# A change to a kernel

A Trainium2 kernel in raw Bass for eight cores. Each change is traced through the code before it is run; then its result is given, and at the end why.

## The inputs

The reference program's inputs, by name, type and shape, before any split over the cores:

~~~text
L0_attn_hidden_states: float32 [8, 512, 128]
L0_attn_Wq: float32 [128, 128]
L0_attn_Wk: float32 [128, 128]
L0_attn_Wv: float32 [128, 128]
L0_attn_Wb: float32 [128, 4]
L0_attn_conv_w_q: float32 [128, 4]
L0_attn_conv_w_k: float32 [128, 4]
L0_attn_conv_w_v: float32 [128, 4]
L0_attn_fir_short_w: float32 [4, 32, 5]
L0_attn_fir_long_w: float32 [4, 32, 64]
L0_attn_mlp_w1: float32 [144, 128]
L0_attn_mlp_b1: float32 [128]
L0_attn_mlp_w2: float32 [128, 4]
L0_attn_mlp_b2: float32 [4]
L0_attn_logit_temp: float32 [1]
L0_attn_conv_res_logit: float32 [4]
L0_attn_rms_w: float32 [32]
L0_attn_Wo: float32 [128, 128]
L0_ffn_W_r: float32 [128, 128]
L0_ffn_W_k: float32 [128, 128]
L0_ffn_W_v: float32 [128, 128]
L0_ffn_mu_r: float32 [128]
L0_ffn_mu_k: float32 [128]
L1_attn_in_proj_w: float32 [512, 128]
L1_attn_conv1d_w: float32 [256, 1, 4]
L1_attn_conv1d_bias: float32 [256]
L1_attn_x_proj_w: float32 [96, 256]
L1_attn_dt_proj_w: float32 [256, 64]
L1_attn_dt_proj_b: float32 [256]
L1_attn_A_log: float32 [256, 16]
L1_attn_D: float32 [256]
L1_attn_conv1db_w: float32 [256, 1, 4]
L1_attn_conv1db_bias: float32 [256]
L1_attn_x_projb_w: float32 [96, 256]
L1_attn_dt_projb_w: float32 [256, 64]
L1_attn_dt_projb_b: float32 [256]
L1_attn_A_b_log: float32 [256, 16]
L1_attn_D_b: float32 [256]
L1_attn_out_proj_w: float32 [128, 256]
L1_attn_fft_conv_w: float32 [512, 512, 5]
L1_attn_fft_conv_b: float32 [512]
L1_ffn_integration_weight: float32 [128]
L1_ffn_mu: float32 [128]
L1_ffn_router_w1: float32 [128, 32]
L1_ffn_router_b1: float32 [32]
L1_ffn_router_w2: float32 [32, 8]
L1_ffn_router_b2: float32 [8]
L1_ffn_halt_w1: float32 [128, 32]
L1_ffn_halt_b1: float32 [32]
L1_ffn_halt_w2: float32 [32, 1]
L1_ffn_halt_b2: float32 [1]
L1_ffn_expert_w1: float32 [8, 256, 64]
L1_ffn_expert_b1: float32 [8, 64]
L1_ffn_expert_w2: float32 [8, 64, 384]
L1_ffn_expert_b2: float32 [8, 384]
L1_ffn_shared_w1: float32 [256, 64]
L1_ffn_shared_b1: float32 [64]
L1_ffn_shared_w2: float32 [64, 384]
L1_ffn_shared_b2: float32 [384]
L1_ffn_shared_weight: float32 []
L1_ffn_refine_w1: float32 [128, 256]
L1_ffn_refine_b1: float32 [256]
L1_ffn_refine_w2: float32 [256, 128]
L1_ffn_refine_b2: float32 [128]
~~~

## The kernel

This version passes the check below. Parts that the changes do not touch are left out, as marked.

~~~python
import concourse.bass as bass
from concourse import mybir
from contextlib import ExitStack
import numpy as np
F32 = mybir.dt.float32
BF16 = mybir.dt.bfloat16
ALU = mybir.AluOpType
ACT = mybir.ActivationFunctionType
AXX = mybir.AxisListType.X
B, L, D = 8, 512, 128
H, DK, CH = 4, 32, 32
NCH = L // CH
FIR_S, FIR_L = 5, 64
NS = 16
NT = L // 128
TAPS = 5
NF = L // 2 + 3
NC = NF + 4
NE, HE = 8, 64
# ... lines 20 to 26 stand in the diff
def shape_tables():
    p = np.arange(128)
    blk = (p[:, None] // 32 == p[None, :] // 32).astype(np.float32)
    i, j = p[:, None] % 32, np.arange(32)[None, :]
    t = {"ident": np.eye(128), "ones_mean": np.full((128, 128), 1 / 128), "head_ones": blk, "head_mean": blk / 32,
         "ident_st": (i == j)}
    for s in (1, 2, 4, 8):
        off = ((i // (2 * s) == j // (2 * s)) & (i // s % 2 == 1) & (j // s % 2 == 0)).astype(np.float32)
        t[f"level{s}"] = off + (i == j) if s > 1 else -off.reshape(4, 32, 32).transpose(0, 2, 1).reshape(128, 32)
    t["row_low"], t["row_high"] = (p % 32 < 16), (p % 32 >= 16)
    t["causal_st"], t["strict_st"] = (i <= j), (i < j)
    sel = np.zeros((128, 4, 16))
    for s in range(4):
        for h in range(4):
            sel[32 * h:32 * h + 32, s, 4 * s + h] = 1 / 32
    t["stat_sel"] = sel.reshape(128, 64)
    prob = np.zeros((128, 4, 128))
    for h in range(4):
        for k in range(4):
            prob[4 * h + k, k, 32 * h:32 * h + 32] = 1
    t["prob_sel"] = prob.reshape(128, 512)
    t["floor"] = np.tile(np.array([0.08, 0.08, 0, 0]), (128, 4))
    t["dec"] = np.tile(np.arange(8, 0, -1.0), (128, 1))
    wsel = np.zeros((128, 2, 128))
# ... lines 51 to 53 left out
def dft_tables():
    k = np.arange(L)
    a = 2 * np.pi * ((k[:, None] * k[None]) % L) / L
    time = np.stack([np.cos(a), np.sin(a)])[:, :, :NF].reshape(2, NT, 128, NF).transpose(2, 0, 1, 3)
# ... lines 58 to 88 left out
EARLY = ((0, 4), (1, 6))
REPS = ((73, 74), (76, 77), (78, 79), (81, 82), (10, 11), (12, 13), (14, 15), (16, 17))
MOVES = tuple(f"out{i}" for i in range(4)) + tuple(f"in{i}" for i in range(len(REPS)))
MARKS = ("du", "values", "tap_weights", "identities", "tap_products", "tap_sums", "near_taps", "short_taps", "delta", "taps_done",
         "hidden", "halted", "halts", "masks", "routes", "weights")
class Sems(dict):
    def __init__(self, nc, stack, stage):
        self.nc, self.stack, self.stage = nc, stack, stage
    def __missing__(self, name):
        self[name] = self.stack.enter_context(self.nc.semaphore(f"{self.stage}_{name}"))
        return self[name]
class StageSems(dict):
    def __init__(self, pool):
        self.pool = pool
    def __missing__(self, name):
        self[name] = self.pool[len(self)]
        return self[name]
# ... lines 106 to 109 left out
def linker(eng, sem):
    n = [0]
    def link(ins):
        n[0] += 1
        ins.then_inc(sem, 1)
        eng.wait_ge(sem, n[0])
    return link
class Mem:
    def __init__(self, nc, ctx):
        sb = lambda n, s, d=F32: ctx.enter_context(nc.sbuf_tensor(n, s, d))
        self.w = sb("weights", [128, WCOLS])
        self.t = sb("tables", [128, TCOLS])
        self.sel = sb("selectors", [128, 16, 128], BF16)
        self.eye = sb("identities", [128, 160], BF16)
        self.fir_groups, self.v_taps = 0, 0
        self.a_rep = sb("decay_rates", [128, 64])
        self.inv = sb("dft_chan_inv", [128, 4, 512])
        self.mixw = sb("token_mix_w", [128, 4, 128])
        self.small = sb("small", [128, 128])
        self.inp_basis = sb("inp_basis", [128, 256])
        self.ones = sb("ones_mean", [128, 128])[:, :]
        self.x = sb("x", [128, L])
        self.hp = sb("h_padded", [128, PAD + L])
        self.work = sb("work", [128, 83, L])
        self.xd, self.hd = self.work[:, 80, :], self.work[:, 81, :]
        self.qkvw = self.work[:, 73:76, :].rearrange("p q (j n) -> p q j n", j=4)
        self.rows = nc.dram_tensor("scan_rows", (4, 128, 2 * L), F32)
        self.dft = self.work[:, DWORK:DWORK + 5, :].rearrange("p a n -> p (a n)")[:, 0:2 * NT * NF].rearrange("p (a t n) -> p a t n", a=2, t=NT)
        self.fw = self.work[:, DWORK + 5:DWORK + 25, :].rearrange("p (t k) n -> p t k n", t=TAPS)
        self.combos = self.work[:, DWORK + 25:DWORK + 34, :].rearrange("p a n -> p (a n)")[:, 0:16 * NC].rearrange("p (q k n) -> p q k n", q=4, k=4)
        self.loads = Sems(nc, ctx, "loaded")
        self.stores = Sems(nc, ctx, "stored")
        self.moved, self.marks = Sems(nc, ctx, "moved"), Sems(nc, ctx, "mark")
        for names, group in ((LOADS, self.loads), (range(2), self.stores), (MOVES, self.moved), (MARKS, self.marks)):
            for name in names:
                group[name]
        self.ps = [ctx.enter_context(nc.psum_tensor(f"ps{i}", [128, 512], F32)) for i in range(8)]
# ... lines 147 to 157 left out
class Half:
    def __init__(self, m, h):
        self.m, self.h_no, self.L, self.NT = m, h, L // 2, NT // 2
        self.cols = slice(self.L * h, self.L * h + self.L)
        self.ones, self.small, self.sel, self.W, self.T = m.ones, m.small, m.sel, m.W, m.T
        self.xd, self.hd = m.xd[:, self.cols], m.hd[:, self.cols]
        self.ps = [m.ps[4 * h + i % 4][:, 0:self.L] for i in range(8)]
# ... lines 165 to 168 left out
def emit(eng, parts):
    due = [(next(p, None), i, p) for i, p in enumerate(parts)]
    due = [x for x in due if x[0] is not None]
    while due:
        _, i, p = due.pop(due.index(min(due, key=lambda x: x[:2])))
        t = next(p, None)
        if t is not None:
            due.append((t, i, p))
class Stream:
    def __init__(self, *stages, pace=1.0):
        self.stages, self.pace = stages, pace
        self.engines = [e for e in COMPUTE if any(e in progs for _, (_, progs) in stages)]
    def program(self, engine, eng, sems, met):
        for i, (start, (_, progs)) in enumerate(self.stages):
            if i and engine in self.engines:
                yield start
                eng.drain().then_inc(met, 1)
                eng.wait_ge(met, i * len(self.engines))
                if isinstance(sems[i], StageSems):
                    eng.drain()
                if isinstance(sems[i - 1], StageSems) and engine == "gpsimd":
                    eng.sem_clear(sems[i - 1].numbers())
            elif i and engine in progs:
                yield start
                eng.wait_ge(met, i * len(self.engines))
                if isinstance(sems[i], StageSems):
                    eng.drain()
            if engine in progs:
                for t in progs[engine](eng, sems[i]):
                    yield start + self.pace * t
# ... lines 199 to 205 stand in the diff
    with ExitStack() as st:
        sems = [stage_sems(nc, st, x, STAGE_SEMS) for x in streams]
        mets = [st.enter_context(nc.semaphore(f"stage_met_{i}")) for i in range(len(streams))]
        with nc.Block() as block:
            for engine, open_ in (("sync", block.sync), ("tensor", block.tensor), ("vector", block.vector),
                                  ("scalar", block.scalar), ("gpsimd", block.gpsimd)):
                if any(engine in progs for x in streams for _, (_, progs) in x.stages):
                    open_(lambda eng, engine=engine: emit(eng, [x.program(engine, eng, sems[i], mets[i]) for i, x in enumerate(streams)]))
        nums = [x.num for group in sems for S in group for x in (S.pool if isinstance(S, StageSems) else S.values())] + [x.num for x in mets]
        nc.gpsimd.sem_clear(range(min(nums), max(nums) + 1))
        nc.all_engine_barrier()
def ln_tensor(nc, pe, S, m, x, scr, banks, loaded=0):
    yield 0
    if loaded:
        pe.wait_ge(m.loads["x"], 16)
        pe.wait_ge(S["zeros"], 1)
    nc.tensor.matmul(m.ps[banks[0]][:, :], m.ones, x, start=True, stop=True).then_inc(S["ln_mean"], 1)
    yield 3
    pe.wait_ge(S["ln_squared"], 1)
    nc.tensor.matmul(m.ps[banks[1]][:, :], m.ones, m.s(scr[1]), start=True, stop=True).then_inc(S["ln_var"], 1)
    yield 8
def ln_vector(nc, v, S, m, x, h, scr, banks):
    yield 1
# ... lines 229 to 263 left out
def load_taps(sp, m, d, first, end):
    src = d["fw"].rearrange("p (t k n) -> p t k n", t=TAPS, k=4)
    sp.dma_start(m.fw[:, first:end, :, :], src[:, first:end, :, :]).then_inc(m.loads["taps_fft"], 16)
# ... lines 267 to 274 left out
def constants(nc, m):
    prep, sm = prep_of(m), m.small
    AT = 45
    def vector(v, S):
        yield AT + 44
# ... lines 280 to 288 left out
        yield AT + 62
# ... lines 290 to 299 left out
        yield AT + 143
# ... lines 301 to 308 left out
    def scalar(a, S):
        yield AT + 1
        a.wait_ge(S["projected"], 1)
        nc.scalar.activation(m.inp_basis[:, :], m.ps[7][:, 0:256], ACT.Copy)
        yield AT + 52
# ... lines 314 to 318 left out
        yield AT + 139
# ... lines 320 to 322 left out
        yield AT + 159
        a.wait_ge(S["decay_rows"], 1)
        nc.scalar.activation(m.a_rep[:, :], m.ps[7][:, 256:320], ACT.Copy)
    def tensor(pe, S):
        yield AT
# ... lines 328 to 332 left out
        yield AT + 146
# ... lines 334 to 360 left out
SHIFTS, REACH = 4, 60
# ... lines 362 to 407 left out
def stream_stat(nc, m, what, s, first=0, end=L, start=False, stop=False):
    bank, row, src = {"mean": (MEAN_PS, 0, streams_of(m)[s]), "sq": (SQ_PS, 32, m.s(STREAM_SQ[s])), "abs": (ABS_PS, 64, m.s(STREAM_ABS[s]))}[what]
    return nc.tensor.matmul(m.ps[bank][row:row + 16, first:end], m.T("stat_sel")[:, 16 * s:16 * s + 16], src[:, first:end], start=start, stop=stop)
def hidden(nc, m, h, first=0, end=L):
    return nc.tensor.matmul(m.ps[HID_PS[h]][:, first:end], m.W("W1x"), m.h[:, first:end], start=(first == 0), stop=False)
def st_over_chunks(mask):
    return mask.unsqueeze(1).to_broadcast([128, NCH, 32])
def l0_inputs(nc, m, d):
    vs = m.work[:, VS:VS + 2, :].rearrange("p a n -> p (a n)")[:, 64:64 + L]
    def sync(sp, S):
# ... lines 418 to 421 left out
        for q in range(4):
            for j in range(SHIFTS):
                first = 64 - REACH - j
                sp.dma_start(shifted_values(m)[32 * j:32 * j + 32, q, :], padded[32 * q:32 * q + 32, first:first + REACH + L]).then_inc(m.loads["shifted"], 16)
        sp.wait_ge(m.marks["delta"], 1)
# ... lines 427 to 435 left out
    def tensor(pe, S):
        yield 0
        yield from ln_tensor(nc, pe, S, m, m.x[:, :], (0, 1, 2), (0, 1), loaded=16)
# ... lines 439 to 454 left out
    def scalar(a, S):
        yield 0
        yield from ln_scalar(nc, a, S, m, (0, 1, 2), (0, 1))
# ... lines 458 to 524 left out
def l0_delta(nc, m):
# ... lines 526 to 548 left out
    def tensor(pe, S):
# ... lines 550 to 623 left out
        for s, first in ((0, True), (3, False)):
            for what in ("mean", "sq"):
                stream_stat(nc, m, what, s, start=first)
# ... lines 627 to 640 left out
        for s, first in ((0, True), (3, False)):
            stream_stat(nc, m, "abs", s, start=first)
# ... lines 643 to 667 left out
    def vector(v, S):
# ... lines 669 to 726 left out
        nc.vector.transpose(m.s(DELTA), m.s(AU)).then_inc(m.marks["delta"], 1)
# ... lines 728 to 809 left out
    return "delta", {"tensor": tensor, "vector": vector, "scalar": scalar, "gpsimd": gpsimd}
def l0_gate(nc, m):
# ... lines 812 to 886 left out
    def vector(v, S):
# ... lines 888 to 911 left out
        for k in range(1, 4):
# ... lines 913 to 915 left out
            add = nc.vector.tensor_tensor(m.s(O), m.s(O), m.s(T2), ALU.add)
# ... lines 917 to 927 left out
def l0_ffn(nc, m):
    R, K, K2 = 3, 4, 5
    def tensor(pe, S):
        yield 0
        yield from ln_tensor(nc, pe, S, m, m.x[:, :], (0, 1, 2), (0, 1))
        pe.wait_ge(S["h_ready"], 1)
        for i in range(2):
            nc.tensor.matmul(m.ps[2 + i][:, :], m.mixw[:, 2 * i, :], m.h, start=True, stop=False)
            nc.tensor.matmul(m.ps[2 + i][:, :], m.mixw[:, 2 * i + 1, :], m.hp[:, PAD - 1:PAD - 1 + L], start=False, stop=True).then_inc(S["rk"], 1)
        yield 16
        pe.wait_ge(S["k_act"], 1)
        nc.tensor.matmul(m.ps[4][:, :], m.W("Wvf"), m.s(K2), start=True, stop=True).then_inc(S["kv"], 1)
    def scalar(a, S):
        yield 0
        yield from ln_scalar(nc, a, S, m, (0, 1, 2), (0, 1))
        yield 11
        a.wait_ge(S["rk"], 1)
        nc.scalar.activation(m.s(R), m.ps[2][:, :], ACT.Tanh, scale=0.5).then_inc(S["r"], 1)
        a.wait_ge(S["rk"], 2)
        nc.scalar.activation(m.s(K), m.ps[3][:, :], ACT.Relu).then_inc(S["relu"], 1)
    def vector(v, S):
        yield 0
        yield from ln_vector(nc, v, S, m, m.x[:, :], m.h, (0, 1, 2), (0, 1))
        yield 15
        v.wait_ge(S["relu"], 1)
        nc.vector.tensor_tensor(m.s(K2), m.s(K), m.s(K), ALU.mult).then_inc(S["k_act"], 1)
        yield 17
        v.wait_ge(S["kv"], 1)
        v.wait_ge(S["r"], 1)
        nc.vector.scalar_tensor_tensor(m.s(R), m.s(R), 1.0, m.ps[4][:, :], ALU.add, ALU.mult).then_inc(S["rv"], 1)
        v.wait_ge(S["rv"], 1)
        nc.vector.scalar_tensor_tensor(m.x[:, :], m.s(R), 0.5, m.x[:, :], ALU.mult, ALU.add)
    return "ffn", {"tensor": tensor, "vector": vector, "scalar": scalar}
C_PC = 3
C_ZS, C_ROWS = 8, 10
C_X1 = (4, 5, 6, 7)
SKIP = 29
C_XT, C_XP, C_T = 18, 20, 23
C_ACC = 33
C_CREP, C_H, C_DBU, C_HC = 0, (4, 5, 31, 80), (22, 75, 6, 7), 23
C_XC = (18, 19, 20, 21)
C_YQ, C_U = 35, 35
YW = NC + 4
def channel_spectra(m):
    return m.work[:, C_YQ:C_YQ + 3, :].rearrange("p a n -> p (a n)")[:, 0:4 * YW].rearrange("p (k n) -> p k n", k=4)
C_TH = (2, 32)
ROW_ORDER = [2 * e + k for k in range(2) for e in range(2)]
def load_rows(sp, m, q):
    i, b, buf = ROW_ORDER[q // 4], q % 4, q % len(REPS)
    at = C_ROWS + 2 * i
    src = m.work[32 * b:32 * b + 32, at:at + 2, :].rearrange("p a n -> p (a n)") if q < 4 else m.rows[i, 32 * b:32 * b + 32, :]
    pair = m.work[:, REPS[buf][0]:REPS[buf][1] + 1, :].rearrange("p a n -> p (a n)")
    for r in range(4):
        sp.dma_start(pair[32 * r:32 * r + 32, :], src).then_inc(m.moved[f"in{buf}"], 16)
delta_of = lambda m, i: m.s(C_ROWS + 2 * i)
du_of = lambda m, i: m.s(C_ROWS + 2 * i + 1)
CONV_Q = {"odd": ((3, 4), (0, 1, 2)), "even": ((0, 1, 2), (3, 4))}
UNIT_PS = (6, 7)
def conv_products(m, o, part):
    yq, col = channel_spectra(m), slice(128 * o, 128 * o + 128)
    near = lambda q, k: m.combos[:, q - 1, k, :] if q else yq[:, k, 2:2 + NC]
    return [(m.fw[:, (2, 1, 0, 3, 4)[q], k, col], near(q, k)) for k in range(4) for q in CONV_Q[part][k // 2]]
def row_parts(nc, m, e):
    pc = m.work[0:32, C_PC, :].bitcast(BF16).rearrange("p (e n) -> p e n", e=2)[:, e, :]
    below = lambda q: m.work[32 * q:32 * q + 32, C_PC, :].bitcast(BF16).rearrange("p (e n) -> p e n", e=2)[:, e, :]
    full, rest, mid = x_dbl_of(m, e)[0:32, :], m.mixw[0:32, :, :].rearrange("p a n -> p (a n)"), m.inp_basis[0:32, :].bitcast(BF16)
# ... lines 994 to 1000 left out
def l1_inputs(nc, m):
# ... lines 1002 to 1006 left out
    def near(r):
        y = yq[:, 2 * r:2 * r + 2, :]
        return [(m.combos[:, q, 2 * r:2 * r + 2, :], y[:, :, 2 + off:2 + off + NC], y[:, :, 2 - off:2 - off + NC], op)
                for q, (off, op) in enumerate([(o, op) for op in (ALU.add, ALU.subtract) for o in (1, 2)])]
    def tensor(pe, S):
        yield 0
        yield from ln_tensor(nc, pe, S, m, m.x[:, :], (0, 1, 2), (0, 1))
# ... lines 1014 to 1025 left out
        pe.wait_ge(S["xt_sb"], 2)
        def spectrum(i):
            if i >= 2:
                pe.wait_ge(S["spectra"], i - 1)
            for t in range(NT):
                last = nc.tensor.matmul(m.ps[DFT_PS[i]][:, 0:NF], xt4[:, t, 128 * (i % 2):128 * (i % 2) + 128], m.dft[:, i // 2, t, :],
                                        start=(t == 0), stop=(t == NT - 1))
            last.then_inc(S["dft"], 1)
        def x_dbl(e):
            for k in range(2):
                pe.wait_ge(S["x1"], 2 * e + k + 1)
                last = nc.tensor.matmul(m.ps[XDBL_PS[e]][:, :], m.W("xproj")[:, 256 * e + 128 * k:256 * e + 128 * k + 128], m.s(C_X1[2 * e + k]),
                                        start=(k == 0), stop=(k == 1))
            last.then_inc(S["xdbl"], 1)
        def dt(e):
            pe.wait_ge(S["xd"], e + 1)
            for i in (2 * e, 2 * e + 1):
                nc.tensor.matmul(m.ps[DT_PS[i]][:, :], m.W("dtproj")[:, 128 * i:128 * i + 128], x_dbl_of(m, e), start=True, stop=True).then_inc(S["dt"], 1)
        spectrum(0)
        x_dbl(0)
        spectrum(1)
        pe.wait_ge(S["xz_used"], 4)
        dt(0)
        x_dbl(1)
        dt(1)
        spectrum(2)
        spectrum(3)
        pe.wait_ge(S["near0"], 1)
        pe.wait_ge(S["spectra"], 4)
        pe.wait_ge(S["delta"], 2)
        for unit, end in EARLY:
            ps = conv_products(m, 0, ("odd", "even")[unit])
            for j in range(end):
                nc.tensor.matmul(m.ps[UNIT_PS[unit]][:, 0:NC], ps[j][0], ps[j][1], start=(j == 0), stop=False)
    def scalar(a, S):
        yield 0
        yield from ln_scalar(nc, a, S, m, (0, 1, 2), (0, 1))
        for k in range(2):
            yield 9 + k
            a.wait_ge(S["xz"], k + 1)
            nc.scalar.activation(xp[:, k, 4:4 + L], m.ps[XZ_PS[k]][:, :], ACT.Copy).then_inc(S["xz_used"], 1)
        for k in range(2):
            a.wait_ge(S["xz"], k + 3)
            nc.scalar.activation(m.s(C_ZS + k), m.ps[XZ_PS[2 + k]][:, :], ACT.Silu).then_inc(S["xz_used"], 1)
        yield 14
        def x1(i):
            a.wait_ge(S["conv"], i + 1)
            nc.scalar.activation(m.s(C_X1[i]), m.s(C_T + i), ACT.Silu).then_inc(S["x1"], 1)
        def spectrum(i):
            a.wait_ge(S["dft"], i + 1)
            nc.scalar.activation(yq[:, i, 2:2 + NF], m.ps[DFT_PS[i]][:, 0:NF], ACT.Copy, scale=(0.5, -0.5)[i // 2]).then_inc(S["spectra"], 1)
        def x_dbl(e):
            a.wait_ge(S["xdbl"], e + 1)
            nc.scalar.activation(x_dbl_of(m, e), m.ps[XDBL_PS[e]][:, :], ACT.Copy).then_inc(S["xd"], 1)
        def softplus(i):
            a.wait_ge(S["sp_in"], i + 1)
            nc.scalar.activation(m.s(C_T + i), m.s(C_T + i), ACT.Exp).then_inc(S["sp_exp"], 1)
            a.wait_ge(S["sp_exp"], i + 1)
            nc.scalar.activation(m.s(C_T + i), m.s(C_T + i), ACT.Ln, bias=m.small[:, 122:123]).then_inc(S["sp_ln"], 1)
        x1(0)
        a.wait_ge(S["xt"], 1)
# ... lines 1087 to 1102 left out
        for k in range(2):
            for e, out in enumerate((C_ACC + k, SKIP + k)):
                nc.scalar.activation(m.s(out), m.s(C_X1[2 * e + k]), ACT.Copy, scale=m.W("Dp")[:, 2 * e + k:2 * e + k + 1]).then_inc(S["skip"], 1)
    def vector(v, S):
# ... lines 1107 to 1112 left out
        yield from ln_vector(nc, v, S, m, m.x[:, :], m.h, (0, 1, 2), (0, 1))
# ... lines 1114 to 1127 left out
        def delta_du(i):
            v.wait_ge(S["sp_ln"], i + 1)
            nc.vector.scalar_tensor_tensor(delta_of(m, i), m.ps[DT_PS[i]][:, :], m.W("dtb")[:, i:i + 1], m.s(C_T + i), ALU.add, ALU.max).then_inc(S["delta"], 1)
            v.wait_ge(S["delta"], i + 1)
# ... lines 1132 to 1151 left out
    def sync(sp, S):
        def store(i):
            sp.wait_ge(m.marks["du"], i + 1)
            sp.dma_start(m.rows[i, :, :].rearrange("p (a n) -> p a n", a=2), m.work[:, C_ROWS + 2 * i:C_ROWS + 2 * i + 2, :]).then_inc(m.moved[f"out{i}"], 16)
        yield 40
        sp.wait_ge(m.marks["du"], 1)
        for q in range(4):
            load_rows(sp, m, q)
        yield 43
        for i in range(1, 4):
            store(i)
    def gpsimd(g, S):
        yield 0
        link = linker(g, S["pool_chain"])
        link(nc.gpsimd.memset(yq[:, :, 0:2], 0.0))
        link(nc.gpsimd.memset(yq[:, :, YW - 2:YW], 0.0))
        g.wait_ge(S["xd"], 1)
        for step in row_parts(nc, m, 0):
            link(step)
        for r in range(2):
            g.wait_ge(S["spectra"], 2 * r + 2)
            y = yq[:, 2 * r:2 * r + 2, :]
            mirror, ends = y[:, :, 2 + NF:6 + NF], y[:, :, 6:2:-1]
            link(nc.gpsimd.tensor_copy(mirror, ends) if r == 0 else nc.gpsimd.tensor_scalar(mirror, ends, -1.0, None, ALU.mult))
            for out, a, b, op in near(r):
                last = nc.gpsimd.tensor_tensor(out, a, b, op)
# ... lines 1178 to 1183 stand in the diff
    xc = lambda o: m.s(C_XC[o])
    sq = xc
    HALF = L // 2 + 1
    DA_PS, B_PS, C_PS, SUM_PS, OUT_PS, POWER_PS = (0, 1), (2, 3), 4, 5, 6, 7
    TILE_COUNT, GROUP = 64, 4
    GROUPS = TILE_COUNT // GROUP
    PHASES = [(k, e) for k in range(2) for e in range(2)]
    def tile_of(i):
        ph, ng, b = i // 16, i % 16 // 4, i % 4
        k, e = PHASES[ph]
        return k, e, ng, b
    rep_no = lambda i: 4 * (i // 16) + i % 4
    last_tile = lambda q: 16 * (q // 4) + 12 + q % 4
    pair_of = lambda i: REPS[rep_no(i) % len(REPS)]
    loaded = lambda i: (m.moved[f"in{rep_no(i) % len(REPS)}"], 64 * (rep_no(i) // len(REPS) + 1))
    hs = [m.s(i) for i in C_H]
    hc = lambda i: m.s(C_HC + i % 8)
    h_of, dbu_of = (lambda i: hs[i % len(hs)]), (lambda i: m.s(C_DBU[i % 4]))
    da_of = lambda i: m.ps[DA_PS[i % 2]]
    units = ([("conv", o, part) for o in range(4) for part in ("odd", "even")]
             + [("chan", t, 0) for t in range(NT)] + [("time", j, part) for j in range(4) for part in ("odd", "even")])
    CONV, CHAN, TIME = 0, 8, 12
    width = {"conv": NC, "chan": L, "time": HALF}
    bank = lambda i: m.ps[UNIT_PS[i % 2]]
    def products(i):
        kind, a, b = units[i]
        if kind == "conv":
            return conv_products(m, a, b)
# ... lines 1212 to 1214 left out
        odd = b == "odd"
        col = 128 * c + 256 * (r != odd)
        return [(u[:, t, col:col + 128], m.dft[:, int(odd), t, 0:HALF]) for t in range(NT)]
    cut = lambda unit, size: [(unit, j, min(j + size, len(products(unit)))) for j in range(0, len(products(unit)), size)]
    order = [(unit, end, len(products(unit))) for unit, end in EARLY]
    order += [x for i in range(CONV + len(EARLY), CHAN) for x in cut(i, 5)]
# ... lines 1221 to 1230 left out
    def operands(unit, first, end):
        kind = units[unit][0]
        free = [("leave", unit - 2)] if first == 0 and unit >= 2 else []
        return free + {"conv": [], "chan": [("xc", end - 1)], "time": [("leave", CHAN + end - 1)]}[kind]
    ROW_PARTS_AT = (0, 1, 2, 3, 4, 5)
    LAGS = {"join": 2, "xc": 2, "rates": 2, "leave": 0, "unit": 0, "stats": 1}
    def plan():
# ... lines 1238 to 1243 left out
        after = {("leave", u_): [("unit", u_)] for u_ in range(len(units))}
# ... lines 1245 to 1259 left out
        at = {engine: [] for engine in ("pieces", "scalar", "pool", "vector", "tensor")}
        for i in range(TILE_COUNT):
            ready = lambda what: all(ended.get(x, i) + LAGS.get(x[0], 0) < i for x in what)
            pieces = []
            while todo and spent + cost(todo[0]) / 2 <= total * min(1, (i + 1) / SPECTRAL_END) and ready(operands(*todo[0])):
# ... lines 1265 to 1267 left out
                if closes(x):
                    ended[("unit", x[0])] = i
            at["pieces"].append(pieces)
            slack = min(slack + 0.45, 0.9)
            for engine, queues, room in (("scalar", scalar, 1.0 - 0.6 * c_copied(i)), ("pool", pool, 0.01 if slack > -1.0 else 0.0), ("vector", vector, 1.0), ("tensor", tensor, 1.0)):
                now = []
                for queue in queues:
                    while queue and ready(after[queue[0]]):
                        need = takes[queue[0][0]] + 0.22 * (queue[0][0] == "leave" and units[queue[0][1]][0] == "chan")
                        if need > room and engine != "pool" or room <= 0:
                            break
                        room -= need
                        if engine == "pool":
# ... lines 1281 to 1283 left out
                at[engine].append(now)
# ... lines 1285 to 1299 left out
    def tensor(pe, S):
        yield 0
        def b_rows(g):
            _, e, ng, _ = tile_of(GROUP * g)
# ... lines 1304 to 1308 left out
        def c_rows(g):
            _, e, ng, _ = tile_of(GROUP * g)
            if g:
                pe.wait_ge(S["c_sb"], g)
            nc.tensor.matmul(m.ps[C_PS][:, :], m.sel[0:96, 4 + ng, :], pc[0:96, e, :], start=True, stop=True).then_inc(S["c_rows"], 1)
        def skip(k):
            pe.wait_ge(S["skip"], k + 1)
            if k:
                pe.wait_ge(S["y"], 1)
            nc.tensor.matmul(m.ps[SUM_PS][:, :], m.T("ident"), m.s(C_ACC + k), start=True, stop=False)
        def project(k, what, first=False, last=False):
            return nc.tensor.matmul(m.ps[OUT_PS][:, :], m.W("outp")[:, 128 * k:128 * k + 128], what, start=first, stop=last)
        def power(k):
            pe.wait_ge(S["unit_out"], len(units))
            pe.wait_ge(S["squares"], 2 * k + 2)
            if k:
                pe.wait_ge(S["mag_log"], 1)
            for j in range(2):
                last = nc.tensor.matmul(m.ps[POWER_PS][:, :], m.T("ident"), sq(2 * k + j), start=(j == 0), stop=(j == 1))
            last.then_inc(S["power"], 1)
        def add(g):
            if g in (0, GROUPS // 2):
                skip(int(g > 0))
            for i in range(GROUP * g, GROUP * g + GROUP):
                if i < TILE_COUNT - 1:
                    pe.wait_ge(S["hc"], i + 1)
                else:
                    pe.wait_ge(S["hc_last"], 1)
                q = slice(32 * (i % 4), 32 * (i % 4) + 32)
                nc.tensor.matmul(m.ps[SUM_PS][q, :], m.T("ident_st"), hc(i), start=False, stop=(i % 32 >= 28)).then_inc(S["summed"], 1)
        b_rows(0)
        c_rows(0)
        for i in range(TILE_COUNT):
            g = i // GROUP
            if i % GROUP == 0 and g + 1 < GROUPS:
                b_rows(g + 1)
                c_rows(g + 1)
            for unit, first, end in at["pieces"][i]:
                kind = units[unit][0]
                if first == 0 and unit >= 2:
                    pe.wait_ge(S["unit_out"], unit - 1)
                if kind == "chan":
                    pe.wait_ge(S["xc"], end)
                if kind == "time":
                    pe.wait_ge(S["unit_out"], CHAN + end)
                ps = products(unit)
                for j in range(first, end):
                    last = nc.tensor.matmul(bank(unit)[:, 0:width[kind]], ps[j][0], ps[j][1], start=(j == 0), stop=(j == len(ps) - 1))
                if end == len(ps):
                    last.then_inc(S["unit"], 1)
            for what, k in at["tensor"][i]:
                if what == "power":
                    power(k)
                    continue
                if k == 0:
                    pe.wait_ge(S["unit_out"], len(units))
                pe.wait_ge(S["branch"], k + 1)
                project(k, sq(2 * k), first=(k == 0))
                if k:
                    pe.wait_ge(S["y"], 1)
                    project(0, m.s(C_ACC))
            if i % GROUP == 2 and g:
                add(g - 1)
        add(GROUPS - 1)
        pe.wait_ge(S["y"], 2)
        project(1, m.s(C_ACC + 1), last=True).then_inc(S["proj"], 1)
    def scalar(a, S):
        yield 0
        def c_copy(g):
# ... lines 1378 to 1380 left out
            nc.scalar.activation(m.s(C_CREP + g % 2), m.ps[C_PS][:, :], ACT.Copy).then_inc(S["c_sb"], 1)
        def leave(i):
            kind, p, b = units[i]
            w = width[kind]
            a.wait_ge(S["unit"], i + 1)
# ... lines 1386 to 1388 left out
            elif b == "odd":
# ... lines 1390 to 1426 left out
        do = {"leave": leave, "tanh": tanh, "gate": gate, "square": square, "log": log, "mag": mag, "rstd": rstd, "branch": branch}
        for i in range(TILE_COUNT):
            k, e, ng, b = tile_of(i)
            if i >= 2:
                a.wait_ge(S["h"], i - 1)
            if ng == 0:
                a.wait_ge(*loaded(i))
            c = 16 * b + 4 * (2 * e + k) + ng
            nc.scalar.activation(da_of(i)[:, :], m.s(pair_of(i)[0]), ACT.Exp, scale=m.a_rep[:, c:c + 1]).then_inc(S["da"], 1)
            if i == 0:
                c_copy(0)
            if c_copied(i):
                c_copy(i // GROUP + 1)
            for what, which in at["scalar"][i]:
                do[what](which)
    def vector(v, S):
        yield 0
        link = linker(v, S["chain"])
        def dbu(i):
            _, _, ng, _ = tile_of(i)
            v.wait_ge(S["b_rows"], i // GROUP + 1)
            if ng == 0:
                v.wait_ge(*loaded(i))
            if i >= len(C_DBU):
                v.wait_ge(S["h"], i - len(C_DBU) + 1)
            nc.vector.tensor_tensor(dbu_of(i), m.s(pair_of(i)[1]), m.ps[B_PS[i // GROUP % 2]][:, :], ALU.mult).then_inc(S["dbu"], 1)
        dbu(0)
        for i in range(TILE_COUNT):
            if i + 1 < TILE_COUNT:
                dbu(i + 1)
            _, e, _, _ = tile_of(i)
            v.wait_ge(S["dbu"], i + 1)
            v.wait_ge(S["da"], i + 1)
            if i >= len(hs):
                v.wait_ge(S["hc"], i - len(hs) + 1)
            s = slice(None) if e == 0 else slice(None, None, -1)
            nc.vector.tensor_tensor_scan(h_of(i)[:, s], da_of(i)[:, s], dbu_of(i)[:, s], 0.0, ALU.mult, ALU.add).then_inc(S["h"], 1)
            if i == HALF_SUM:
                v.wait_ge(S["summed"], TILE_COUNT // 2)
                nc.vector.tensor_tensor(m.s(C_ACC), m.s(C_ZS), m.ps[SUM_PS][:, :], ALU.mult).then_inc(S["y"], 1)
            for _, k in at["vector"][i]:
                v.wait_ge(S["mag"], k + 1)
                nc.vector.bn_stats(area[:, 64 + 8 * k:70 + 8 * k], sq(2 * k)).then_inc(S["bn"], 1)
                v.wait_ge(S["bn"], k + 1)
                nc.vector.bn_aggr(area[:, k:k + 9:8], area[:, 64 + 8 * k:70 + 8 * k]).then_inc(S["stats"], 1)
        last = TILE_COUNT - 1
        v.wait_ge(S["h"], last + 1)
        v.wait_ge(S["c_sb"], GROUPS)
        v.wait_ge(S["summed"], last - 7)
        nc.vector.tensor_tensor(hc(last), h_of(last), m.s(C_CREP + (GROUPS - 1) % 2), ALU.mult).then_inc(S["hc_last"], 1)
        v.wait_ge(S["summed"], TILE_COUNT)
        nc.vector.tensor_tensor(m.s(C_ACC + 1), m.s(C_ZS + 1), m.ps[SUM_PS][:, :], ALU.mult).then_inc(S["y"], 1)
        v.wait_ge(S["proj"], 1)
        nc.vector.tensor_tensor(m.xd[:, :], m.x[:, :], m.ps[OUT_PS][:, :], ALU.add)
    def gpsimd(g, S):
        yield 0
        link = linker(g, S["pool_chain"])
        def combine(j):
            unit = (CONV, TIME)[j // 4] + 2 * (j % 4) + 1
            kind, p, _ = units[unit]
            odd, out = m.s(C_TH[p % 2]), xc(p)
            plus, minus = (ALU.add, ALU.subtract) if kind == "conv" or p % 2 else (ALU.subtract, ALU.add)
            low = 3 if kind == "conv" else 1
            g.wait_ge(S["unit_out"], unit + 1)
            if kind == "conv":
                link(nc.gpsimd.tensor_tensor(out[:, L - 2:L], out[:, NC - 2:NC], odd[:, NC - 2:NC], plus))
            link(nc.gpsimd.tensor_tensor(out[:, HALF:L + 1 - low], out[:, HALF - 2:low - 1:-1], odd[:, HALF - 2:low - 1:-1], minus))
            nc.gpsimd.tensor_tensor(out[:, 0:HALF], out[:, 0:HALF], odd[:, 0:HALF], plus).then_inc(S["combined"], 1)
        def finish(p):
            g.wait_ge(S["gated"], p + 1)
            nc.gpsimd.tensor_tensor(xc(p), xc(p), m.s(C_TH[p % 2]), ALU.mult).then_inc(S["xc"], 1)
        def rates(k):
            g.wait_ge(S["rstd"], k + 1)
            nc.gpsimd.tensor_tensor(stat(4, k), stat(3, k), sm[:, 114 + k:115 + k], ALU.mult)
            link(nc.gpsimd.tensor_tensor(stat(5, k), stat(3, k), sm[:, 118 + k:119 + k], ALU.mult))
            nc.gpsimd.tensor_tensor(stat(6, k), stat(5, k), stat(0, k), ALU.mult).then_inc(S["rates"], 1)
        for k in range(2):
            nc.gpsimd.tensor_tensor(m.s(C_ACC + k), m.s(C_ACC + k), m.s(SKIP + k), ALU.add).then_inc(S["skip"], 1)
        parts = row_parts(nc, m, 1)
        do = {"join": combine, "xc": finish, "rates": rates}
        for i in range(TILE_COUNT):
            if i < TILE_COUNT - 1:
                g.wait_ge(S["h"], i + 1)
                g.wait_ge(S["c_sb"], i // GROUP + 1)
                if i >= 8:
                    g.wait_ge(S["summed"], i - 7)
                nc.gpsimd.tensor_tensor(hc(i), h_of(i), m.s(C_CREP + i // GROUP % 2), ALU.mult).then_inc(S["hc"], 1)
            if i in ROW_PARTS_AT:
                g.wait_ge(S["hc"], i + 1)
                if i < ROW_PARTS_AT[-1]:
                    link(next(parts))
                else:
                    next(parts).then_inc(S["row_parts"], 1)
                    g.wait_ge(S["row_parts"], 1)
            for what, which in at["pool"][i]:
                do[what](which)
    return "scan", {"sync": sync, "tensor": tensor, "vector": vector, "scalar": scalar, "gpsimd": gpsimd}
MASK, RF, HID, HM = DWORK, DWORK + 6, DWORK + 7, DWORK + 12
WGT = DWORK + 4
INT, VEL, HALT = DWORK + 16, DWORK + 17, DWORK + 18
SG, SA, SPT, XM, ACCV, TA = DWORK + 19, DWORK + 22, DWORK + 25, DWORK + 28, DWORK + 29, DWORK + 30
TOK, ONE_HOT = 71, 72
TILES = 4
# ... lines 1530 to 1533 left out
def l1_route(nc, m, halves):
# ... lines 1535 to 1539 left out
    second = hot.rearrange("p t (g k) -> p t g k", g=2)[:, :, :, 8:16]
# ... lines 1541 to 1626 left out
    def vector(v_, S):
# ... lines 1628 to 1640 left out
        for r, top in enumerate((mx, m2)):
# ... lines 1642 to 1649 left out
            else:
                link(nc.vector.tensor_tensor(e8(eq), e8(eq), b8(picked), ALU.is_equal))
                nc.vector.tensor_copy(second, twice(e8(eq))).then_inc(S["one_hot"], 1)
# ... lines 1653 to 1666 left out
OUTS = [[(w, s) for w in kinds for s in range(3)] for kinds in ("bg", "bag")]
STEPS_AT = 17.0
W_AT = STEPS_AT + 2.7
def expert_times():
# ... lines 1671 to 1675 left out
    start, end, t = {}, {}, STEPS_AT
    for x in order:
        start[x] = t
        t += {"hid": 5.1 if x[1] < 2 else 1.1, "out": 1.1}.get(x[2], (0.65, 2.6, 1.9)[x[3]])
        end[x] = t
    return start, end
def l1_steps(nc, m, out_dram):
# ... lines 1683 to 1688 left out
    before = (0, len(OUTS[0]))
    start, end = expert_times()
    at = lambda it, what, s=0: start[(h_no, it, what, s)]
    done = lambda it, what, s=0: end[(h_no, it, what, s)]
# ... lines 1693 to 1695 left out
    def tensor(pe, S):
        for it in range(2):
# ... lines 1698 to 1709 left out
            for i, (what, s) in enumerate(OUTS[it]):
# ... lines 1711 to 1723 left out
                for j in ((i,), (i, i + 1), ())[s]:
                    if j >= TILES:
                        free, of = OUTS[it][j - TILES]
                        if free == "b":
                            pe.wait_ge(S["softplus"], 3 * it + of + 1)
# ... lines 1729 to 1863 left out
def fold_weights(nc, m, d):
    rows = lambda r: m.fw[:, :, r, :]
    RE_LOW, IM_HIGH, IM_LOW, RE_HIGH = range(4)
    AT = 144
# ... lines 1868 to 1871 left out
    def row_piece(v, S, j):
        t, i, part = j // 4, j % 4 // 2, j % 2
        low, high, first, second, fold = ((RE_LOW, RE_HIGH, RE_LOW, RE_HIGH, ALU.subtract), (IM_LOW, IM_HIGH, IM_HIGH, IM_LOW, ALU.add))[i]
        row = lambda r: m.fw[:, t, r, :]
        if part == 0:
            nc.vector.tensor_tensor(row(high), row(first), row(second), ALU.subtract).then_inc(S["differences"], 1)
# ... lines 1878 to 1892 left out
            for j in range(done, done + room):
                if j == 0:
                    v.wait_ge(m.loads["taps_fft"], 16)
                if j == 4 * FW_FIRST:
                    v.wait_ge(m.loads["taps_fft"], 32)
                if j == 20:
                    v.wait_ge(m.loads["edges"], 32)
                    v.wait_ge(S["sums"], 10)
                if j < 20:
                    row_piece(v, S, j)
                else:
                    tap_piece(v, S, j - 20)
            done += room
    def scalar(a, S):
        yield FFN + 5.5
        a.wait_ge(S["sums"], 10)
        a.wait_ge(m.loads["edges"], 32)
        nc.scalar.activation(tap(2), tap(2), ACT.Copy, scale=2.0)
    def sync(sp, S):
        yield AT + 9
        sp.wait_ge(S["sums"], 10)
        for i, r in enumerate((RE_HIGH, IM_HIGH)):
            sp.dma_start(m.fw[0:1, :, r, :], d["edge"][i:i + 1, :].rearrange("o (t n) -> o t n", t=TAPS)).then_inc(m.loads["edges"], 16)
        for name in ("dft", "inverse_dft"):
# ... lines 1917 to 1928 stand in the diff
def lay_out(inputs, np):
    g = {k: np.asarray(v) for k, v in inputs.items()}
    A = lambda n: g["L0_attn_" + n]
    F = lambda n: g["L0_ffn_" + n]
    C = lambda n: g["L1_attn_" + n]
    E = lambda n: g["L1_ffn_" + n]
    z = lambda *s: np.zeros(s, np.float32)
    rows = lambda a: np.tile(np.reshape(a, (1, -1)), (128, 1))
    cols = lambda a: np.reshape(a, (-1, 128)).T
    w = {}
    w["Wb"] = np.repeat(A("Wb"), 32, axis=1)
    w["fir_s"] = A("fir_short_w").reshape(128, FIR_S)
    w["fir_l"] = A("fir_long_w").reshape(128, FIR_L)
    w["W1x"] = A("mlp_w1")[:128]
    t = z(128, 4, 128)
    for h in range(4):
        for s in range(4):
            for k in range(4):
                t[32 * k + 4 * s + h, h] = A("mlp_w1")[128 + 4 * s + k]
    w["W1s"] = t
    w["b1"], w["W2"], w["b2"] = A("mlp_b1"), A("mlp_w2"), rows(A("mlp_b2"))
    w["temp"], w["res"], w["rms"] = rows(A("logit_temp")), rows(A("conv_res_logit")), np.tile(A("rms_w"), 4)
    w["Wo"] = A("Wo")
    w["Wvf"], w["mur"], w["muk"] = F("W_v").T, F("mu_r"), F("mu_k")
    w["inp"] = C("in_proj_w").T
    both = lambda a, b: np.stack([C(a), C(b)])
# ... lines 1955 to 1994 left out
    arrays = {"w": np.concatenate([w[name].reshape(128, -1) for name, _ in WEIGHTS], 1)}
# ... lines 1996 to 2000 left out
    arrays["fw"] = np.stack([re[:, :128], high(im), im[:, :128], high(re)], 1).transpose(2, 0, 1, 3).reshape(128, -1)
    arrays["edge"] = np.stack([im[:, 128], re[:, 128]]).reshape(2, -1)
# ... lines 2003 to 2007 left out
def kernel(**inputs):
    import numpy as _np
    import concourse.bacc as _bacc
    from concourse import mybir as _mybir
    from concourse.bass_utils import run_bass_kernel_spmd as _run
# ... lines 2013 to 2015 left out
    per_core = [dict({f"in_{name}_dram": a for name, a in shared.items()}, in_x_dram=tokens[c:c + 1]) for c in range(B)]
# ... lines 2017 to 2022 left out
~~~

## The check

Each version is built for the chip and then run in the instruction-level simulator with its race detector on. The run must end, and the outputs must be finite and agree with the reference within bounds. A version can fail by a data race, a semaphore race, a deadlock, NaN or inf, wrong values, a read of memory that it has not written, or a refusal by the build. The simulator fills memory that was never written with NaN and refuses most reads of bytes that still belong to an earlier tile.

## Change 1, to the kernel above

~~~diff
--- before.py
+++ after.py
@@ -20,7 +20,8 @@
 PAD = 4
 DWORK = 39
 SP_CAP = 40.0
-STAGE_SEMS = 38
+SCAN_AT = 55
+STAGE_SEMS = (60, 38)
 GELU_TANH = "gelu_and_others"
 SQRT = "sqrt_and_others"
 LN_EXP = "natural_log_exp_and_others"
@@ -199,7 +200,7 @@
 def stage_sems(nc, stack, stream, count):
     if "gpsimd" not in stream.engines or len(stream.stages) == 1:
         return [Sems(nc, stack, name) for _, (name, _) in stream.stages]
-    pools = [[stack.enter_context(nc.semaphore(f"pool{side}_{i}")) for i in range(count)] for side in range(2)]
+    pools = [[stack.enter_context(nc.semaphore(f"pool{side}_{i}")) for i in range(count[side])] for side in range(2)]
     return [StageSems(pools[i % 2]) for i in range(len(stream.stages))]
 def run_block(nc, *streams):
     streams = [x if isinstance(x, Stream) else Stream((0, x)) for x in streams]
@@ -1178,6 +1179,21 @@
             if r == 0:
                 last.then_inc(S["near0"], 1)
     return "proj", {"sync": sync, "tensor": tensor, "vector": vector, "scalar": scalar, "gpsimd": gpsimd}
+class Named(dict):
+    def __init__(self, base, of):
+        self.base, self.of = base, of
+    def __missing__(self, name):
+        self[name] = self.base[f"{self.of}_{name}"]
+        return self[name]
+def l1_joined(nc, m):
+    (_, first), (_, second) = l1_inputs(nc, m), l1_core(nc, m)
+    def program(engine):
+        def run(eng, S):
+            yield from first[engine](eng, Named(S, "in"))
+            for t in second[engine](eng, Named(S, "scan")):
+                yield SCAN_AT + t
+        return run
+    return "projscan", {engine: program(engine) for engine in first}
 def l1_core(nc, m):
     pc = m.work[:, C_PC, :].bitcast(BF16).rearrange("p (e n) -> p e n", e=2)
     u = m.work[:, C_U:C_U + 4, :]
@@ -1917,12 +1933,12 @@
             sp.wait_ge(m.loads[name], 16)
     return "fold", {"sync": sync, "vector": vector, "scalar": scalar}
 def build(nc, d, out):
-    AT = (38, 142, 195, 215, 270)
+    AT = (38, 142, 195, 215)
     with ExitStack() as ctx:
         m = Mem(nc, ctx)
         def mixing_stages():
             return Stream((0, l0_inputs(nc, m, d)), (AT[0], l0_delta(nc, m)), (AT[1], l0_gate(nc, m)),
-                          (AT[2], l0_ffn(nc, m)), (AT[3], l1_inputs(nc, m)), (AT[4], l1_core(nc, m)))
+                          (AT[2], l0_ffn(nc, m)), (AT[3], l1_joined(nc, m)))
         halves = [Half(m, h) for h in range(2)]
         run_block(nc, mixing_stages(), constants(nc, m), fold_weights(nc, m, d))
         run_block(nc, Stream((0, l1_route(nc, m, halves))), *[Stream((0, l1_steps(nc, v, out))) for v in halves])
~~~

### Trace

1. Hunks in order.
   - Constants: `STAGE_SEMS` becomes `(60, 38)` and `SCAN_AT = 55` is added.
   - `stage_sems`: pool side 0 gets 60 semaphores and side 1 gets 38, through `count[side]`.
   - New `Named` prefixes semaphore names with `in_` or `scan_`. New `l1_joined` runs the `l1_inputs` program and then the `l1_core` program of each engine as one stage, with the second offset by 55.
   - `build`: `AT` loses 270, and the last two stages become one. The buffers touched are every buffer shared by the two, with all eight PSUM banks.

2. Is the naming sound? Each engine builds its own `Named(S, "in")`, but `self.base[f"{self.of}_{name}"]` goes to the one shared `StageSems`, so `in_xd` is a single semaphore on all engines. `in_skip` and `scan_skip` are different, as are `in_pool_chain` and `scan_pool_chain`. `linker` starts its count at 0 in each program, which matches a fresh `scan_pool_chain`. The prefixing therefore creates no mixed counts.

3. Do the pools suffice? Stages are now 0 inputs, 1 delta, 2 gate, 3 ffn, 4 projscan. Side `i % 2` gives projscan side 0, with 60. The printed proj names (ln_*, h_ready, xz, xz_used, xt, xt_sb, spectra, dft, x1, xdbl, xd, dt, near0, delta, conv, sp_in, sp_exp, sp_ln, skip, chains) come to roughly 25. The printed scan names (b_rows, c_rows, c_sb, skip, y, unit_out, squares, mag_log, power, hc, hc_last, summed, xc, unit, branch, proj, h, da, dbu, mag, bn, stats, chain, pool_chain, combined, gated, rstd, rates, row_parts) come to about 30, and some lines are left out. About 55 to 60 fits as far as the print shows. The stage pools grow from 76 to 98 against the 256 on the core, of which some are reserved, and the other semaphores cannot be fully counted.

4. Clearing of side 0. On entry to stage 3, gpsimd runs `eng.sem_clear(sems[i - 1].numbers())` for gate. On entry to stage 4 every engine waits on `met` for `4 * len(self.engines)`, and gpsimd gives its own increment for stage 4 after that clear in its program. Stage 4 increments on side 0 therefore follow the clear. Nothing here changes its form.

5. What went with the removed boundary? Between proj and scan, each compute engine used to do `eng.drain().then_inc(met, 1)` and `eng.wait_ge(met, 5 * len(self.engines))`. That was a full join: every proj access by any engine was complete before any scan access. The new `run` has only `yield SCAN_AT + t`. A yield orders emission inside `emit`. It places no instruction on the chip. Every cross-engine dependency from proj to scan now needs a wait that covers it, direct or through a chain of waits.

6. The first instructions of the scan on gpsimd are `nc.gpsimd.tensor_tensor(m.s(C_ACC + k), m.s(C_ACC + k), m.s(SKIP + k), ALU.add).then_inc(S["skip"], 1)` for k = 0, 1. They read slots 33, 34 and 29, 30 and write 33, 34. Who writes those? The proj scalar program does, at its end: `nc.scalar.activation(m.s(out), m.s(C_X1[2 * e + k]), ACT.Copy, scale=...).then_inc(S["skip"], 1)`, with out = 33, 29 for k=0 and 34, 30 for k=1. That increments `in_skip`.
   Does gpsimd wait on it? Its proj program waits on `in_xd` ≥ 1, on its own chain, and on `in_spectra` ≥ 2 and then 4. Its scan program emits only `link = linker(...)`, which waits for nothing, before the adds. `scan_skip` is what the adds themselves increment.
   Can `in_spectra` ≥ 4 cover the copies? An increment of `in_spectra` comes from a `spectrum(i)` activation. The four copies are the last scalar instructions of proj, after the left-out lines 1087 to 1102, and they increment only `in_skip`. An earlier activation's completion says nothing of a later one. So the Pool read and write of slots 33/34, and the read of 29/30, are unordered with ScalarE's writes. This is a fault on printed lines alone.

7. The combos. gpsimd writes `near(1)`, `m.combos[:, q, 2:4, :]`, after `in_spectra` ≥ 4. Only r == 0 gives `last.then_inc(S["near0"], 1)`, and the tensor program waits only for that. EARLY leaves unit 0 at product 4. CONV_Q["odd"] is ((3, 4), (0, 1, 2)), so products 0 to 3 are k = 0, 1 with q = 3, 4, and products 4 onward are k = 2, 3 with q = 0, 1, 2. Product 5 reads `m.combos[:, 0, 2, :]`, part of near(1).
   In the scan, a conv piece has `{"conv": []}` as operands. Its only wait is `unit_out` when `first == 0 and unit >= 2`, so unit 0 from j = 4 has none of its own. Could `add` cover it? The first `pe.wait_ge(S["hc"], 1)` sits in add(0), called at i = 6 after that trip's pieces. The plan fills pieces from i = 0 in proportion to `(i + 1) / SPECTRAL_END`, whose value is left out, so early conv pieces very probably precede it. `b_rows` has unprinted waits, and near(1)'s final op itself increments nothing. A second unordered pair is likely here.

8. `pc` rows for e = 0. `c_rows(0)` reads `pc[0:96, 0, :]` with no wait when g = 0. gpsimd writes parts of them in `row_parts(nc, m, 0)` through `in_pool_chain`. The tensor program does hold `pe.wait_ge(S["near0"], 1)` in proj, and near0 is incremented after the linked row parts, each of which gpsimd waited for. That order closes this pair.

9. The PSUM banks. Scalar's first `da` writes ps[0] after `loaded(0)`, and vector's `delta_du(i)` reads `m.ps[DT_PS[i]]`. The DT_PS values are left out, so nothing is claimed here. The first loads follow `m.marks["du"]` ≥ 1, which covers only tile 0's delta.

10. Does anything hang first? The scan waits on `S` name scan increments that all still exist: `scan_skip` from gpsimd, `scan_c_sb` from scalar, `scan_h` from vector. Per engine the order is proj and then scan, as before. No cycle appears, and each operand's engine and memory is unchanged, so no build refusal shows in print.

11. Weighing. The accumulator add on Pool against the scalar skip copies is unordered on every schedule, since no semaphore connects them, and the race detector should name it. The near(1) combos read by TensorE are a probable second. Stale values would only be a consequence of these. The remaining doubt lies in unprinted semaphore totals. The forecast is a data race at the seam of the joined stages.

Verdict before the run: it fails with a data race (chance of passing: 4 in 100).

### Result

The version failed with a data race.

~~~text
RaceCondition: Single-core race (core 0)
READ(work) without proper synchronization with prior op WRITE(work) which is Activation instruction #112, but this READ is only synchronized with Activation instructions through #111.
Prior Instruction I-2629 : ACT Activation out=[dt.float32@work_set+16896:[[42496, 128], [1, 512]]] in=[dt.float32@work_set+2048:[[42496, 128], [1, 512]], 0, dt.float32@weights_set+2734:[[7637, 128], [1, 1]], 0] func=ActivationFunctionType.Copy  update:S[pool0_48]++1
Current Instruction I-3016 :  PL TensorTensor out=[dt.float32@work_set+16896:[[42496, 128], [1, 512]]] in=[dt.float32@work_set+16896:[[42496, 128], [1, 512]], dt.float32@work_set+14848:[[42496, 128], [1, 512]]] op=AluOpType.add  update:S[pool0_23]++1
~~~

## Trying a fix

Step 6 found it: Activation #112 writes slot 33 (offset 16896), updating `in_skip` (`pool0_48`), and Pool's add, updating `scan_skip` (`pool0_23`), knows Activation only through #111. Pool needs `in_skip` at 4. Step 7's combos and step 9's banks also lost the join; `near0` and `du` waits restore those.

~~~diff
--- before.py
+++ after.py
@@ -1059,4 +1059,6 @@
             for j in range(end):
                 nc.tensor.matmul(m.ps[UNIT_PS[unit]][:, 0:NC], ps[j][0], ps[j][1], start=(j == 0), stop=False)
+        pe.wait_ge(S["near0"], 2)
+        pe.wait_ge(m.marks["du"], 4)
     def scalar(a, S):
         yield 0
@@ -1105,4 +1107,5 @@
             for e, out in enumerate((C_ACC + k, SKIP + k)):
                 nc.scalar.activation(m.s(out), m.s(C_X1[2 * e + k]), ACT.Copy, scale=m.W("Dp")[:, 2 * e + k:2 * e + k + 1]).then_inc(S["skip"], 1)
+        a.wait_ge(m.marks["du"], 4)
     def vector(v, S):
         yield 0
@@ -1177,6 +1180,6 @@
             for out, a, b, op in near(r):
                 last = nc.gpsimd.tensor_tensor(out, a, b, op)
-            if r == 0:
-                last.then_inc(S["near0"], 1)
+            last.then_inc(S["near0"], 1)
+        g.wait_ge(S["skip"], 4)
     return "proj", {"sync": sync, "tensor": tensor, "vector": vector, "scalar": scalar, "gpsimd": gpsimd}
 class Named(dict):
~~~

Pool now waits for all four copies. TensorE waits for both `near` groups, and TensorE and ScalarE wait for the fourth `du` before reusing PSUM. Every awaited increment depends only on earlier work, so no cycle appears, and no semaphore name is added. The removed join also covered left-out reads, bank numbers and scan DMAs; a second hidden race there is the main risk. A pass is somewhat more likely than not. Chance of passing: 66 in 100.

The patched version passed the check.

The run confirms that the patched version passes; it was not run on a chip. `g.wait_ge(S["skip"], 4)` cures the reported fault, though no hunk was tested alone. The `near0` and `du` waits add more order than the printed lines require: TensorE's and ScalarE's whole scan waits for them. The `du` waits guess at left-out banks and increments, which step 9 left open.

## Why change 1 failed

The rule that decides the case is in the Trainium skill's architecture overview: engines run independently and synchronize only through semaphores. Before the change, the stage boundary protected these lines: each compute engine's `eng.drain().then_inc(met, 1)`, then `eng.wait_ge(met, ...)`. A chip could be harmed by the missing wait too, with Pool adding stale data or ScalarE overwriting the sum (not run).

The trace in hindsight. The forecast was right, by the reported pair: step 6 decided it, on top of step 5's lost join. The result reports the race on slot 33 only; slot 29, which the same add reads, and the second add's slots 34 and 30 share the missing wait, so by the printed lines they are unordered as well. Step 5 puts the join too widely where it says every access: the printed proj lines of `sync` start DMAs without waiting for them to complete, and the scan waits for its row loads on `m.moved` through `loaded(i)`. The build also settles step 3's doubt: the 60 semaphores of side 0 and the total sufficed.

Step 7's second fault, `near(1)` against TensorE, rested partly on the unprinted `SPECTRAL_END` and `b_rows` waits, and the message does not name it; it stays likely. The patched version orders that pair whatever those lines hold: both groups now raise `near0`, and TensorE waits for 2 before its scan. Step 9 left `DT_PS` open, and neither run settles it, since the `du` waits were not tried alone.

To carry over. When a drain-and-wait join between two stages is replaced by emission order, list the last reads and writes of each engine in the first stage and find, for each first access on another engine that conflicts with them, a wait, direct or through a chain of waits, on a semaphore raised by those accesses or by a later instruction of that engine whose completion covers them.
